# A change to a kernel

A Trainium2 kernel in raw Bass. Each change is traced through the code before it is run; then its result is given, and at the end why.

## The inputs

From the reference program:

~~~python
kernel_name = 'mk_decoder_postln_d1_seqx_r4_9d6765'
~~~

The reference program's inputs, by name, type and shape:

~~~text
x: float32 [16, 256, 256]
ctx_1024: float32 [16, 256, 256]
L0_attn_norm_w: float32 [256]
L0_attn_skip_w: float32 [512, 256]
L0_attn_in_w: float32 [512, 256]
L0_attn_conv_w: float32 [512, 1, 4]
L0_attn_conv_b: float32 [512]
L0_attn_Wd1: float32 [64, 512]
L0_attn_Wd2_w: float32 [512, 64]
L0_attn_Wd2_b: float32 [512]
L0_attn_WB: float32 [16, 512]
L0_attn_WC: float32 [16, 512]
L0_attn_A_log: float32 [512, 16]
L0_attn_W_D: float32 [512]
L0_attn_out_w: float32 [256, 512]
L0_xattn_Wq_w: float32 [256, 256]
L0_xattn_Wq_b: float32 [256]
L0_xattn_Wk_w: float32 [256, 256]
L0_xattn_Wk_b: float32 [256]
L0_xattn_Wv_w: float32 [256, 256]
L0_xattn_Wv_b: float32 [256]
L0_xattn_Wo_w: float32 [256, 256]
L0_xattn_Wo_b: float32 [256]
L0_ffn_gate_w: float32 [15, 256]
L0_ffn_fc1_w: float32 [15, 512, 256]
L0_ffn_fc1_b: float32 [15, 512]
L0_ffn_geglu_mult: float32 [15, 256]
L0_ffn_fc2_w: float32 [15, 256, 256]
L0_ffn_fc2_b: float32 [15, 256]
L0_ffn_s_fc1_w: float32 [1024, 256]
L0_ffn_s_fc1_b: float32 [1024]
L0_ffn_s_geglu_mult: float32 [512]
L0_ffn_s_fc2_w: float32 [256, 512]
L0_ffn_s_fc2_b: float32 [256]
~~~

## The kernel

This version passes the check below. Parts that the changes do not touch are left out, as marked.

~~~python
import numpy as np
import concourse.bass as bass
from concourse import mybir
from contextlib import ExitStack
F32 = mybir.dt.float32
BF16 = mybir.dt.bfloat16
ALU = mybir.AluOpType
ACT = mybir.ActivationFunctionType
AXX = mybir.AxisListType.X
P = 128
B, L, D = 16, 256, 256
T = B * L
TT = L // P
NT = T // P
DC = D // P
EI = 512
EC = EI // P
# ... lines 18 to 21 left out
MB = 4
EB = P // MB
NQ = NS // MB
JB = P // EB
# ... lines 26 to 33 left out
PARTS = 3
# ... lines 35 to 40 left out
NH = 16
DK = D // NH
HC = NH // DC
HG = 4
# ... lines 45 to 47 left out
CTX = 5
# ... lines 49 to 56 left out
        self.eng, self.sem, self.base, self.per, self.n = eng, sem, base, per, 0
    def link(self, ins):
        self.n += 1
        ins.then_inc(self.sem, 1)
        self.eng.wait_ge(self.sem, self.base + self.n)
    def close(self):
        assert self.n == self.per, (self.n, self.per)
def mamba_phase(nc, dram, X, ident, qk):
    with ExitStack() as ctx:
        def sb(name, shape, dt=F32):
            return ctx.enter_context(nc.sbuf_tensor(name, shape, dt))
        def ps(name, shape, dt=F32):
            return ctx.enter_context(nc.psum_tensor(name, shape, dt))
        def sem(name):
            return ctx.enter_context(nc.semaphore(name))
# ... lines 72 to 81 left out
        a_neg = sb("a_neg", [P, EC, NQ, JB])
        conv_diag = sb("conv_diag", [P, EC, TAPS, P])
# ... lines 84 to 91 stand in the diff
        nt2 = sb("nt2", [P, NT])
        xn = sb("xn", [P, TT, D])
        xnT = sb("xnT", [P, DC, L])
# ... lines 95 to 105 left out
        delta_n = [qk.common[1][:, :, :, :].rearrange("p a c t -> p (a c) t").rearrange("p (j c) t -> p j c t", c=2),
# ... lines 107 to 112 left out
        hc = sb("hc", [P, HCS, JB, L])
        y_gated = sb("y_gated", [P, EC, L])
# ... lines 115 to 123 stand in the diff
        dup_dram = nc.dram_tensor("dup_rows", (B, 2, 2, P, 2 * L), F32, kind="Internal").ap()
        bc_dram = nc.dram_tensor("bc_rows", (B, MB, 2 * NQ * L), F32, kind="Internal").ap()
        x_first, x_next, x_in, w_first, w_loaded, w_last = (
            sem(n) for n in ("x_first", "x_next", "x_in", "w_first", "w_loaded", "w_last"))
        delta_first, dx_first = sem("delta_first"), sem("dx_first")
        diag_made, rstd_made, ms_made, root_made, pads_set, init_chain = (
            sem(n) for n in ("diag_made", "rstd_made", "ms_made", "root_made", "pads_set",
                             "init_chain"))
        f_xn, f_tr, f_xnT, f_in, f_xin, f_skip, f_skip_raw, f_conv, f_u = (
            sem("f_" + n) for n in ("xn", "tr", "xnT", "in", "xin", "skip", "skip_raw", "conv", "u"))
        f_db, f_db_sb, f_z, f_zabs, f_zexp, f_zln, f_zcor, f_sp, f_delta, f_dx = (
# ... lines 135 to 137 left out
        delta_dup = [sem(f"delta_dup{j}") for j in range(2)]
        dx_dup = [sem(f"dx_dup{j}") for j in range(2)]
        s_decay, s_inject, s_h, s_hc, s_hc_pool, s_sum, s_sum_pool = (
            sem("s_" + n) for n in ("decay", "inject", "h", "hc", "hc_pool", "sum", "sum_pool"))
        gated, out_done, row_step, root_step, x_made = (
            sem("t_" + n) for n in ("gated", "out", "row_step", "root_step", "x"))
        STATS, MEAN = range(1, 3)
        RES, VAR, LOG, ROOT, VR, VRR, OFF, INV, SHIFT = range(1, 10)
        def row(b, step):
            return b * MEAN + step
# ... lines 148 to 155 left out
        def hc_count(k):
# ... lines 157 to 167 stand in the diff
            return 1 if k == 0 else k // 2 + 2
        ctx_rows = [h_pool[:, j // 2, j % 2 * DC:(j % 2 + 1) * DC, :] for j in range(AHEAD)]
# ... lines 170 to 175 left out
        q_parts = [as_parts(bc_n[0][:, j, 0:PARTS, :]) for j in range(MADE)]
        k_cos, k_sin, k_w = (delta_n[1][:, j, :, :] for j in range(3))
# ... lines 178 to 183 stand in the diff
        CONV_ORDER = (2, 3, 0, 1)
        FIRST, NEXT, REST = slice(0, TT), slice(TT, NT // 4), slice(NT // 4, NT)
        W_FIRST, W_LATER = 4, 8
        @block.sync
        def _(sp):
# ... lines 189 to 192 left out
            for dst, src in ((w_db[:, :, :], dram["db_wT"].rearrange("(c p) r -> p c r", p=P)),
# ... lines 194 to 198 left out
                sp.dma_start(dst, src).then_inc(w_loaded, 16)
# ... lines 200 to 204 left out
            for dst, src in ((k_cos, dram["cosT"].rearrange("(c p) t -> p c t", p=P)),
# ... lines 206 to 218 stand in the diff
                    sp.wait_ge(qk.k_saved, 16 * AHEAD)
# ... lines 220 to 246 left out
            def spread_dx(b, hf):
                if b >= 1:
                    sp.wait_ge(s_inject, inject_count((b - 1) * ITERS + (hf + 1) * ITERS // 2 - 1))
                sp.wait_ge(dx_saved, 16 * (b * 2 + hf + 1))
# ... lines 251 to 258 stand in the diff
                    sp.wait_ge(delta_saved, 16)
                    spread_chunk(delta_n[0], 0, 0, delta_first)
# ... lines 261 to 269 left out
                if b == 0:
                    sp.wait_ge(qk.kr_made, AHEAD)
                    sp.wait_ge(qk.p_k, AHEAD)
                spread_delta(b, 1)
                spread_dx(b, 1)
                if b == 0:
                    sp.wait_ge(qk.k_split, AHEAD)
# ... lines 277 to 282 stand in the diff
                    sp.dma_start(to[i * DK:(i + 1) * DK, c * HC:(c + 1) * HC, :], of_v[:, c, :, part, :]
# ... lines 284 to 289 left out
            for dst, src in ((q_cos, dram["cosT"].rearrange("(c p) t -> p c t", p=P)),
                             (q_sin, dram["sinT"].rearrange("(c p) t -> p c t", p=P)),
# ... lines 292 to 297 stand in the diff
            sp.wait_ge(s_decay, (B - 1) * ITERS + ITERS // 2)
# ... lines 299 to 340 left out
            def link(ins):
                links[0] += 1
                ins.then_inc(qk.chain, 1)
                g.wait_ge(qk.chain, links[0])
# ... lines 345 to 372 left out
        def _(act):
# ... lines 374 to 377 left out
            for n, (dst, src) in enumerate(loads):
                act.dma_start(dst, src).then_inc(w_first if n < 2 else w_loaded, 16)
            act.preload_act_table_set(EXP_LN)
            def root(part, n):
                act.wait_ge(ms_made, n + 1)
# ... lines 383 to 397 stand in the diff
            def take_xin(b, hf):
                act.wait_ge(f_in, b * 2 + hf + 1)
                nc.scalar.activation(xin[:, hf * 2:hf * 2 + 2, TAPS - 1:], (ps_a if hf else ps_b)[:, :, :],
                                     ACT.Copy).then_inc(f_xin, 1)
            def take_skip(b, hf):
                act.wait_ge(f_skip, b * 2 + hf + 1)
                src = ps_h[0][:, hf * 2:hf * 2 + 2, :] if b == 0 else (ps_a if hf else ps_b)[:, :, :]
                nc.scalar.activation(skip_raw[:, hf * 2:hf * 2 + 2, :], src,
                                     ACT.Copy).then_inc(f_skip_raw, 1)
            def silus(b):
# ... lines 408 to 413 left out
                for n, c in enumerate(CONV_ORDER):
                    if n % 2 == 0:
                        act.wait_ge(f_conv, b * 2 + n // 2 + 1)
                    nc.scalar.activation(u[q][:, c, :], (ps_b if c // 2 else ps_a)[:, c % 2, :], ACT.Silu,
                                         bias=conv_b[:, c:c + 1]).then_inc(f_u, 1)
# ... lines 419 to 421 left out
                nc.scalar.activation(skip[q][:, :, :], skip_raw[:, :, :], ACT.Silu).then_inc(f_u, 1)
                if b == 0:
# ... lines 424 to 430 stand in the diff
            def softplus_exp(b, hf):
                at, src = slice(hf * 2, hf * 2 + 2), ps_b if hf else ps_a
# ... lines 433 to 436 left out
                nc.scalar.activation(zabs[:, at, :], src[:, :, :], ACT.Abs, scale=2.0).then_inc(f_zabs, 1)
# ... lines 438 to 515 left out
            def take_k(n):
# ... lines 517 to 520 left out
                last.then_inc(qk.kb_made, 1)
# ... lines 522 to 527 stand in the diff
                act.wait_ge(diag_made, BQ_SCALED)
# ... lines 529 to 567 left out
            for k in range(B * ITERS):
                b, i = divmod(k, ITERS)
                front, entry, tail = b < B - 1, b < B - 2, b > 0
# ... lines 571 to 577 left out
                if front and i in (5, 7):
# ... lines 579 to 584 stand in the diff
                    take_delta(b + 1, 1)
# ... lines 586 to 603 left out
        def _(v):
# ... lines 605 to 639 left out
            v.wait_ge(root_made, EXP_A)
# ... lines 641 to 647 stand in the diff
                    chain.link(nc.vector.tensor_tensor(bo, bo, bo_hi, ALU.subtract))
                    chain.link(nc.vector.tensor_copy(bo_hi, bo))
                    chain.link(nc.vector.scalar_tensor_tensor(bo_rest, bo_hi, ident[0:PARTS, k:k + 1], bo_rest,
                                                              ALU.mult, ALU.add))
# ... lines 652 to 658 stand in the diff
                n, at = b * 2 + hf, slice(hf * 2, hf * 2 + 2)
                v.wait_ge(f_delta, n + 1)
                if n >= 1:
                    v.wait_ge(dx_saved, 16 * n)
                v.wait_ge(f_u, b * (EC + 1) + EC)
                nc.vector.tensor_tensor(dx[:, :, :], (ps_b if hf else ps_a)[:, :, :], u[b % 2][:, at, :],
                                        ALU.mult).then_inc(f_dx, 1)
# ... lines 666 to 723 left out
# ... lines 724 to 729 stand in the diff
# ... lines 730 to 757 left out
        def _(pe):
# ... lines 759 to 795 left out
            def project_db(b):
                pe.wait_ge(f_u, b * (EC + 1) + EC)
                for k in range(EC):
# ... lines 799 to 806 stand in the diff
                                            start=(c == 0), stop=False, skip_group_check=True)
                last.then_inc(f_z, 1)
            def add_softplus(b, hf):
                n, at, dst = b * 2 + hf + 1, slice(hf * 2, hf * 2 + 2), ps_b if hf else ps_a
# ... lines 811 to 843 left out
            def sums(b, i):
# ... lines 845 to 851 left out
                if nq == 0:
                    b, c = (b, c - 1) if c else (b - 1, EC - 1)
                    if b >= 0:
                        two = 2 in POOL_HC[c]
                        add_state(b, c, 3, not two)
# ... lines 857 to 863 stand in the diff
                    for k in range(EC):
                        last = nc.tensor.matmul(ps_y[1][:, s, :], y_gated[:, k, s * P:(s + 1) * P], w_out[:, k, :],
                                                start=False, stop=(k == EC - 1))
                last.then_inc(out_done, 1)
            def project_k(n):
                pe.wait_ge(qk.kr_made, n + 1)
                if n >= 2:
                    pe.wait_ge(qk.kb_made, n - 1)
# ... lines 872 to 875 left out
# ... lines 876 to 881 stand in the diff
                    for s in range(TT):
                        last = nc.tensor.transpose((ps_a, ps_b)[n][:, c, s * P:(s + 1) * P],
                                                   X[:, n * TT + s, c * P:(c + 1) * P], ident[:, :])
                last.then_inc(qk.p_tr, 1)
            def project_q(n):
                pe.wait_ge(qk.roped, 2 * n + 2)
                pe.wait_ge(qk.got, 16 * qk.LOADS)
# ... lines 889 to 910 left out
# ... lines 911 to 916 stand in the diff
# ... lines 917 to 920 left out
            for k in range(B * ITERS):
                b, i = divmod(k, ITERS)
                front, entry, tail = b < B - 1, b < B - 2, b > 0
# ... lines 924 to 930 left out
                if front and i in (0, 1):
# ... lines 932 to 937 stand in the diff
                if front and i in (7, 9):
# ... lines 939 to 953 left out
class FfnWeights:
    def __init__(self, nc, ctx):
        def sb(name, shape, dt=F32):
            return ctx.enter_context(nc.sbuf_tensor(name, shape, dt))
# ... lines 958 to 966 left out
class RouteTable:
    def __init__(self, nc, ctx):
        def sb(name, shape, dt=F32):
            return ctx.enter_context(nc.sbuf_tensor(name, shape, dt))
# ... lines 971 to 976 left out
class SharedExpert:
# ... lines 978 to 980 left out
        self.ps_x, self.ps_u, self.ps_g, self.ps_y = ps_x, ps_u, ps_g, ps_y
# ... lines 982 to 984 left out
    def signals(nc, ctx):
        return [ctx.enter_context(nc.semaphore("s_" + n)) for n in (
# ... lines 987 to 1042 left out
    def down(self, pe, b):
# ... lines 1044 to 1046 left out
        for s in range(TT):
            for k in range(FSC):
                last = self.nc.tensor.matmul(self.ps_y[:, s, :], self.act_T[:, k, s * P:(s + 1) * P],
                                             self.ffn.down[:, k, :], start=(k == 0), stop=(k == FSC - 1))
# ... lines 1051 to 1057 stand in the diff
        def sem(name):
            return ctx.enter_context(nc.semaphore("f_" + name))
# ... lines 1060 to 1068 left out
        self.got, self.chain = sem("got"), sem("chain")
        self.kr_made, self.p_k, self.kb_made, self.k_split, self.k_saved = (
            sem("a_" + n) for n in ("kr_made", "p_k", "kb_made", "k_split", "k_saved"))
        self.p_tr, self.roped, self.p_q, self.q_made, self.q_split, self.q_saved = (
# ... lines 1073 to 1078 stand in the diff
            return ctx.enter_context(nc.sbuf_tensor(name, shape, dt))
        def ps(name, shape, dt=F32):
            return ctx.enter_context(nc.psum_tensor(name, shape, dt))
# ... lines 1082 to 1090 stand in the diff
        krope_a, krope_b = sb("krope_a", [P, DC, L]), sb("krope_b", [P, DC, L])
# ... lines 1092 to 1095 left out
        V = [sb(f"V{j}", [P, TT, NH, 32]) for j in range(2)]
# ... lines 1097 to 1108 left out
        stats, mv, var = sb("a_stats", [P, TT, 6]), sb("a_mv", [P, TT, 2]), sb("a_var", [P, TT])
        ln_var, r0, r1, r2, r3 = (sb(n, [P, TT]) for n in ("a_ln_var", "a_r0", "a_r1", "a_r2", "a_r3"))
# ... lines 1111 to 1119 left out
        ps_m = [ps(f"ps_m{j}", [P, 2, 256]) for j in range(2)]
# ... lines 1121 to 1123 left out
        pads_set, turn_got = sem("a_pads_set"), front.got
        ctx_in = [sem(f"ctx_in{j}") for j in range(CTX)]
        k_saved, q_saved, pool_chain = front.k_saved, front.q_saved, front.chain
        kr_made, k_split, q_split = front.kr_made, front.k_split, front.q_split
        p_k, p_tr, p_q = front.p_k, front.p_tr, front.p_q
# ... lines 1129 to 1135 stand in the diff
            sem("a_" + n) for n in ("row_step", "root_step", "x2_made", "logits_made"))
        ffn_in, down_in = sem("ffn_in"), sem("down_in")
        scaled, late_got = (sem("ffn_" + n) for n in ("scaled", "late_got"))
# ... lines 1139 to 1146 left out
        RES, STATS, MEAN, VAR, ROOT, NEWTON, INV, NORM = range(1, 9)
        def row(b, step):
            return b * NORM + step
# ... lines 1150 to 1152 left out
        def real(b):
            return 0 <= b < B
# ... lines 1155 to 1157 left out
            return b * 2 + 2
# ... lines 1159 to 1168 stand in the diff
                     (ffn.up[:, :, :], dram["s_fc1T"].rearrange("(c p) e -> p c e", p=P)),
# ... lines 1170 to 1182 left out
        def _(sp):
# ... lines 1184 to 1191 stand in the diff
            def stack(b, c, to, of, saved, order):
                sp.wait_ge(saved, 16 * (b + 1))
                if b >= 2:
                    sp.wait_ge(h_t, (b - 2) * NH + (c + 1) * HC)
# ... lines 1196 to 1213 left out
            for q in range(2):
                sp.dma_start(Ks[q][SR:SR + PARTS, :, :].rearrange("a h t -> a (h t)").rearrange("a (n t) -> a n t", t=P),
                             ones_bf[0:PARTS, None, :].to_broadcast([PARTS, NH * L // P, P])).then_inc(late_got, 16)
# ... lines 1217 to 1221 left out
            stack_k(1, 1)
# ... lines 1223 to 1234 stand in the diff
                    move_max(b, 1)
# ... lines 1236 to 1250 left out
            for e in range(NE):
                at = sp.value_load(table.fill_row[0:1, e:e + 1], min_val=0, max_val=NE * REGION * P - P)
                sp.dma_start(slots_dram[bass.ds(at, P), :], ffn.fill[:, :]).then_inc(late_got, 16)
            sp.wait_ge(late_got, LATE + 16 + 16 * NE)
        @block.gpsimd
        def _(g):
            links = [front.LINKS]
            def link(ins):
                links[0] += 1
# ... lines 1260 to 1266 stand in the diff
                for c in range(DC):
                    last = nc.gpsimd.tensor_tensor(krope_b[:, c, :], ctxT[b % CTX][:, 1 - c, :], sin[:, c, :],
                                                   ALU.mult)
                link(last)
                nc.gpsimd.tensor_tensor(krope_a[:, :, :], krope_a[:, :, :], krope_b[:, :, :],
                                        ALU.add).then_inc(kr_made, 1)
# ... lines 1273 to 1335 left out
            g.wait_ge(sent, 16 * NT * TOPK)
        @block.scalar
        def _(act):
            act.preload_act_table_set(EXP_LN)
            def exps(b, h):
                k = b * NH + h
                act.wait_ge(h_t, k + 1)
# ... lines 1343 to 1348 stand in the diff
                    act.wait_ge(q_split, b)
# ... lines 1350 to 1378 left out
            def take_k(b):
# ... lines 1380 to 1384 left out
                last.then_inc(kb_made, 1)
            later = [(dst, src, route_in) for dst, src in route_loads]
# ... lines 1387 to 1395 stand in the diff
            def scale_shared(c):
# ... lines 1397 to 1408 left out
            for b in range(0, B):
# ... lines 1410 to 1415 stand in the diff
                        take_q(2)
# ... lines 1417 to 1419 left out
                    if real(b) and later and h % 3 == 1:
                        dst, src, got = later.pop(0)
                        act.dma_start(dst, src).then_inc(got, 16)
# ... lines 1423 to 1428 left out
                    if real(b - 3) and h == 8:
# ... lines 1430 to 1442 stand in the diff
            act.preload_act_table_set("gelu_and_others")
            act.wait_ge(h_pv, B * HG)
# ... lines 1445 to 1460 left out
        def _(v):
# ... lines 1462 to 1484 left out
            def rope_q(b):
# ... lines 1486 to 1489 left out
                for c in range(DC):
                    last = nc.vector.tensor_tensor(rope_b[:, c, :], ps_m[0][:, 1 - c, :], sin[:, c, :], ALU.mult)
                last.then_inc(roped, 1)
# ... lines 1493 to 1507 stand in the diff
                                    ps_o[:, :, :].rearrange("p g t -> p (g t)")).then_inc(sum_step, 1)
# ... lines 1509 to 1623 left out
            for b in range(ROUNDS.start, B):
                for h in range(NH):
                    if real(b + 1):
                        row_max(b + 1, h)
                    if b == -1 and h == 9:
# ... lines 1629 to 1637 stand in the diff
                        rope_q(3)
                    if b == 0 and h == 8:
                        add_rope(3)
                    if h == 0:
                        if real(b - 4):
# ... lines 1643 to 1653 stand in the diff
                        take_sums(b - 1)
# ... lines 1655 to 1678 left out
                        residual(b - 1)
# ... lines 1680 to 1687 stand in the diff
# ... lines 1688 to 1745 left out
        def _(pe):
# ... lines 1747 to 1758 left out
            def project_k(b):
                pe.wait_ge(kr_made, b + 1)
                pe.wait_ge(roped, b * 2 + 1)
                project(ps_m[0], wk, krope_a, p_k)
# ... lines 1763 to 1775 stand in the diff
                    last = nc.tensor.matmul(ps_m[1][0:PARTS * HC, 0, s * P:(s + 1) * P],
                                            n_parts[:, s, :, :].rearrange("p a h -> p (a h)"), ident_bf[:, :],
                                            start=True, stop=True)
                last.then_inc(p_n, 1)
# ... lines 1780 to 1851 left out
            for b in range(ROUNDS.start, B):
                for h in range(NH):
# ... lines 1854 to 1861 left out
                    if b == 0 and h == 1:
                        pe.wait_ge(n_made, 1)
# ... lines 1864 to 1875 stand in the diff
# ... lines 1876 to 1893 left out
                    if real(b - 1) and h in (7, 8):
                        if h == 7 and real(b + 3):
                            pe.wait_ge(kb_made, b + 4)
# ... lines 1897 to 1923 stand in the diff
# ... lines 1924 to 1929 left out
# ... lines 1930 to 1938 stand in the diff
# ... lines 1939 to 1985 left out
def feed_forward_phase(nc, dram, X, ident, front, ffn, signals, table, weights, lane, slots_dram, y_dram, out):
    with ExitStack() as ctx:
        def sb(name, shape, dt=F32):
            return ctx.enter_context(nc.sbuf_tensor(name, shape, dt))
        def ps(name, shape, dt=F32):
            return ctx.enter_context(nc.psum_tensor(name, shape, dt))
        def sem(name):
            return ctx.enter_context(nc.semaphore(name))
        half = B // 2
        R, AHEAD = 4, 2
# ... lines 1996 to 2031 left out
        var, root, r0, r1, r2, shift = (moments[:, 8 + j, :] for j in range(6))
# ... lines 2033 to 2036 left out
        ps_y = [ps_yy[j][:, 0, :] for j in range(2)]
# ... lines 2038 to 2462 left out
def load_consts(nc, dram, ident):
    with nc.semaphore("ident_in") as got, nc.Block() as block:
# ... lines 2465 to 2468 left out
def build(nc, dram, out):
    slots_dram = nc.dram_tensor("slot_rows", ((NE * REGION + SPARE_TILES) * P, XW), F32,
                                kind="Internal").ap()
    y_dram = nc.dram_tensor("token_results", ((DUMP_TILES + NT * TOPK) * P, D), F32, kind="Internal").ap()
    with ExitStack() as ctx:
        def sb(name, shape, dt=F32):
            return ctx.enter_context(nc.sbuf_tensor(name, shape, dt))
# ... lines 2476 to 2479 left out
        front = QKFront(nc, ctx)
# ... lines 2481 to 2486 left out
def kernel(**inputs):
# ... lines 2488 to 2499 left out
    arrays = {
# ... lines 2501 to 2507 left out
        "sel": _np.tile(_np.eye(EB, dtype=_np.float32), (MB, 1)),
# ... lines 2509 to 2520 left out
        "ctxT": i["ctx_1024"].transpose(0, 2, 1),
# ... lines 2522 to 2528 stand in the diff
    fill[:, D:D + NE] = _np.arange(NE * P, dtype=_np.float32).reshape(NE, P).T
# ... lines 2530 to 2534 left out
    dram = {k: nc.dram_tensor(f"in_{k}", a.shape, _mybir.dt.from_np(a.dtype), kind="ExternalInput").ap()
            for k, a in arrays.items()}
# ... lines 2537 to 2540 left out
~~~

## The check

Each version is built for the chip and then run in the instruction-level simulator with its race detector on. The run must end, and the outputs must be finite and agree with the reference within bounds. A version can fail by a data race, a semaphore race, a deadlock, NaN or inf, wrong values, a read of memory that it has not written, or a refusal by the build. The simulator fills memory that was never written with NaN and refuses most reads of bytes that still belong to an earlier tile. The race detector takes semaphore waits and drains, with what follows from them, as order. Queue order serves between TensorE's matmuls and transposes, except in the row-tile case below; on another engine it does not order a compute instruction's write after an earlier compute instruction's read, whatever the distance. It also counts as data races, when nothing orders them, two engines on one PSUM bank and 32-partition quadrant, reads included; two matmuls from different row tiles of one tiling mode into one bank and quadrant; and two Pool instructions in which different Q7 cores both read or both write the same 16 partitions, the cores being counted from each operand's start partition. A wait on an engine's compute instruction covers its earlier compute instructions. Most reads of SBUF or PSUM bytes last written under another tensor's name are refused, padding included.

## Change 1, to the kernel above

~~~diff
--- before.py
+++ after.py
@@ -84,8 +84,11 @@
         d_diag = sb("d_diag", [P, EC, P])
         sel = sb("sel", [P, EB])
         half_ident = sb("half_ident", [P, P])
-        x_stats = sb("x_stats", [P, NT, 6])
-        x_mv = sb("x_mv", [P, NT, 2])
+        x_rows = sb("x_rows", [P, NT * 8])
+        x_stats = x_rows[:, 0:NT * 6].rearrange("p (t n) -> p t n", n=6)
+        x_mv = x_rows[:, NT * 6:NT * 8].rearrange("p (t n) -> p t n", n=2)
+        v_w = [sb("v_w0", [P, D])[:, :], x_rows[:, :]]
+        bv_cols = sb("bv_cols", [P, DC, PARTS])
         ms = sb("ms", [P, NT])
         rstd = sb("rstd", [P, NT])
         nt1 = sb("nt1", [P, NT])
@@ -115,9 +118,9 @@
         res = sb("res", [P, TT, D])
         stats = sb("stats", [P, TT, 6])
         mv = sb("mv", [P, TT, 2])
-        var, ln_var, r0, vr, vrr, half_off, r2, minus_mean, shift = (
-            sb(n, [P, TT]) for n in ("var", "ln_var", "r0", "vr", "vrr", "half_off", "r2", "minus_mean", "shift"))
-        ln_eps, one_half = sb("ln_eps", [P, 1]), sb("one_half", [P, 1])
+        columns = sb("columns", [P, 10, TT])
+        var, ln_var, r0, vr, vrr, half_off, r2, minus_mean, shift = (columns[:, j, :] for j in range(9))
+        ln_eps, one_half = columns[:, 9, 0:1], columns[:, 9, 1:2]
         ps_h = [ps(f"ps_h{j}", [P, JB, L]) for j in range(2)]
         ps_y = [ps(f"ps_y{j}", [P, 2, L]) for j in range(2)]
         ps_a, ps_b = ps("ps_a", [P, 2, L]), ps("ps_b", [P, 2, L])
@@ -157,11 +160,16 @@
             return k + 1 - pool_upto[k + 1]
         def pool_count(k):
             return pool_upto[k + 1]
+        def db_count(b):
+            return max(1, 2 * b)
+        def v_count(b):
+            return min(2 * b + 3, 2 * B)
+        BIAS_MADE = 4
         DIAG, W_D2, A_MADE = range(1, 4)
-        BO_STEPS = 9
+        BO_STEPS = 10
         BQ_SCALED = A_MADE + BO_STEPS + 1
         EXP_A = 3
-        K_LOADS = 7
+        K_LOADS = 9
         def roots_at(n):
             return n * 2 + (n > 0)
         def inject_count(k):
@@ -178,6 +186,7 @@
         q_cos, q_sin, q_w, later_w = (qk.common[0][:, j // 2, j % 2 * DC:(j % 2 + 1) * DC, :] for j in range(4))
         q_turned, q_roped = [xnT[:, :, :], xn[:, :, :]], [zexp[:, 0:DC, :], zabs[:, 0:DC, :]]
         q_rows, q_rope_b = [zln[:, j * DC:(j + 1) * DC, :] for j in range(MADE)], zexp[:, DC:2 * DC, :]
+        v_ctx, v_out, wo_first = xn, xnT, delta_n[1][:, JB - 1, :, :]
         bo, bo_rest = res[0:PARTS, 0, :], res[0:PARTS, 1, :]
         bo_hi = y_gated[0:PARTS, 0, 0:D // 2].bitcast(BF16)
         block = ctx.enter_context(nc.Block())
@@ -206,13 +215,15 @@
                              (k_sin, dram["sinT"].rearrange("(c p) t -> p c t", p=P)),
                              (ctx_rows[0], dram["ctxT"][0].rearrange("(c p) t -> p c t", p=P)),
                              (k_w, dram["WkT"].rearrange("(c p) e -> p c e", p=P)),
+                             (wo_first, dram["WoT"].rearrange("(c p) e -> p c e", p=P)),
+                             (bv_cols[:, :, :], dram["bv_cols"]),
                              (qk.bk[:, :], dram["bk"]),
                              (qk.bq[:, :], dram["bq"]),
                              (ctx_rows[1], dram["ctxT"][1].rearrange("(c p) t -> p c t", p=P))):
                 sp.dma_start(dst, src).then_inc(qk.got, 16)
             sp.dma_start(w_out[:, :, :], dram["out_wT"].rearrange("(c p) d -> p c d", p=P)).then_inc(w_last, 16)
             def spread_bc(b):
-                sp.wait_ge(f_db_sb, b + 1)
+                sp.wait_ge(f_db_sb, db_count(b))
                 sp.dma_start(bc_dram[b].rearrange("m (r t) -> (m r) t", t=L), db[DD:DD + NBC, :]).then_inc(bc_saved, 16)
                 sp.wait_ge(bc_saved, 16 * (b + 1))
                 if b == 1:
@@ -251,8 +262,22 @@
                 for m in range(MB):
                     sp.dma_start(dx_n[hf][m * EB:(m + 1) * EB, :, :, :].rearrange("p j c t -> p j (c t)"),
                                  dup_dram[b, 1, hf].rearrange("(j e) r -> e j r", j=JB)).then_inc(dx_dup[hf], 16)
+            def save_v(b):
+                sp.wait_ge(f_db_sb, v_count(b))
+                sp.dma_start(qk.v_dram[b], v_out[:, :, :].rearrange("p s d -> p (s d)")).then_inc(qk.v_saved, 16)
+            def load_ctx(b):
+                if b == 0:
+                    sp.wait_ge(ms_made, 3)
+                    for k in range(DC):
+                        sp.dma_start(v_w[k], dram["WvT"][k * P:(k + 1) * P, :]).then_inc(w_last, 16)
+                sp.wait_ge(f_tr, min(b + 2, B))
+                if b >= 1:
+                    sp.wait_ge(f_db, v_count(b - 1))
+                sp.dma_start(v_ctx[:, :, :], dram["ctxT"][b].rearrange("(c p) t -> p c t", p=P)).then_inc(w_last, 16)
             for b in range(B):
                 spread_bc(b)
+                if b >= 1:
+                    save_v(b - 1)
                 save_delta(b, 0)
                 save_dx(b, 0)
                 if b == 0:
@@ -277,6 +302,7 @@
                     for n in range(AHEAD):
                         sp.dma_start(qk.k_dram[n], k_parts[n].rearrange("p c a t -> p (c a t)")
                                      ).then_inc(qk.k_saved, 16)
+                load_ctx(b)
             def stack(to, c, of, order):
                 of_v = of[0].rearrange("(h d) (c a t) -> d c h a t", d=DK, c=DC, a=PARTS)
                 for i, part in enumerate(order):
@@ -292,6 +318,7 @@
                              (q_w, dram["WqT"].rearrange("(c p) e -> p c e", p=P)),
                              (later_w, dram["WkT"].rearrange("(c p) e -> p c e", p=P))):
                 sp.dma_start(dst, src).then_inc(qk.got, 16)
+            save_v(B - 1)
             sp.wait_ge(s_inject, inject_count((B - 1) * ITERS + ITERS // 2 - 1))
             for c in range(DC):
                 stack(qk.Ks, c, qk.k_dram, K_ORDER)
@@ -383,15 +410,24 @@
                 nc.scalar.activation(nt2[:, part], ms[:, part], ACT.Ln).then_inc(root_made, 1)
                 act.wait_ge(root_made, roots_at(n) + 1)
                 nc.scalar.activation(nt2[:, part], nt2[:, part], ACT.Exp, scale=-0.5).then_inc(root_made, 1)
+            def take_v(b):
+                act.wait_ge(f_db, v_count(b))
+                if b >= 1:
+                    act.wait_ge(qk.v_saved, 16 * b)
+                nc.scalar.activation(v_out[:, :, :], ps_b[:, :, :], ACT.Copy).then_inc(f_db_sb, 1)
             def norm_x(b):
                 if b >= 1:
                     act.wait_ge(f_tr, b)
+                if b >= 2:
+                    act.wait_ge(f_db, v_count(b - 2))
                 for s in range(TT):
                     t = b * TT + s
                     last = nc.scalar.activation(xn[:, s, :], X[:, t, 0:D], ACT.Copy, scale=rstd[:, t:t + 1])
                 last.then_inc(f_xn, 1)
             def scale_xT(b):
                 act.wait_ge(f_tr, b + 1)
+                if b >= 2:
+                    act.wait_ge(qk.v_saved, 16 * (b - 1))
                 for c in range(DC):
                     last = nc.scalar.activation(xnT[:, c, :], ps_a[:, c, :], ACT.Copy, scale=norm_w[:, c:c + 1])
                 last.then_inc(f_xnT, 1)
@@ -424,7 +460,7 @@
                     take_db(0)
                 act.preload_act_table_set(EXP_LN)
             def take_db(b):
-                act.wait_ge(f_db, b + 1)
+                act.wait_ge(f_db, db_count(b))
                 if b >= 1:
                     act.wait_ge(bc_saved, 16 * b)
                 nc.scalar.activation(db[0:DD + NBC, :], ps_a[0:DD + NBC, 0, :], ACT.Copy).then_inc(f_db_sb, 1)
@@ -522,6 +558,8 @@
             def take_turned_q(n):
                 act.wait_ge(qk.p_tr, n + 1)
                 act.wait_ge(f_skip, B * 2)
+                act.wait_ge(f_db, v_count(B - 1))
+                act.wait_ge(qk.v_saved, 16 * B)
                 nc.scalar.activation(q_turned[n], (ps_a, ps_b)[n][:, :, :], ACT.Copy).then_inc(f_xnT, 1)
             def take_q(n):
                 act.wait_ge(qk.p_q, n + 1)
@@ -579,6 +617,8 @@
                     softplus_exp(b + 1, (i - 5) // 2)
                 if front and i == 8:
                     take_delta(b + 1, 0)
+                if i == 5:
+                    take_v(b)
                 if front and i in (6, 8):
                     softplus_log(b + 1, (i - 6) // 2)
                 if front and i == 10:
@@ -641,7 +681,9 @@
             nc.vector.tensor_scalar(a_neg[:, :, :, :], a_neg[:, :, :, :], -1.0, A_LEAST, ALU.mult,
                                     ALU.min).then_inc(diag_made, 1)
             def split_bo():
+                v.wait_ge(pads_set, BIAS_MADE)
                 chain = Chain(v, diag_made, A_MADE, BO_STEPS)
+                chain.link(nc.vector.tensor_tensor(bo, bo, ps_y[0][0:PARTS, 0, :], ALU.add))
                 chain.link(nc.vector.tensor_copy(bo_hi, bo))
                 chain.link(nc.vector.tensor_scalar(bo_rest, bo_hi, ident[0:PARTS, 0:1], None, ALU.mult))
                 for k in range(1, PARTS):
@@ -652,7 +694,6 @@
                 chain.link(nc.vector.tensor_copy(qk.bo_parts, bo_rest))
                 chain.close()
             mean_square(NEXT, 1)
-            split_bo()
             refine(NEXT, 1)
             mean_square(REST, 2)
             def make_dx(b, hf):
@@ -724,6 +765,7 @@
             for n in range(AHEAD):
                 v.wait_ge(qk.kb_made, n + 1)
                 split(k_rows[n], k_parts[n], 18 + 4 * n, qk.k_split)
+            split_bo()
             make_dx(0, 1)
             v.wait_ge(qk.kr_made, AHEAD)
             v.wait_ge(qk.p_k, AHEAD)
@@ -799,8 +841,28 @@
                     last = nc.tensor.matmul(ps_a[0:DD + NBC, 0, :], w_db[:, k, :], u[b % 2][:, k, :],
                                             start=(k == 0), stop=(k == EC - 1))
                 last.then_inc(f_db, 1)
+            def project_v(b):
+                pe.wait_ge(w_last, 16 * (DC + b + 2))
+                if b < B - 1:
+                    pe.wait_ge(f_u, (b + 1) * (EC + 1) + 2)
+                else:
+                    pe.wait_ge(f_delta, B * 2)
+                    pe.wait_ge(f_dx, B * 2)
+                for s in range(TT):
+                    for k in range(DC):
+                        last = nc.tensor.matmul(ps_b[:, s, :], v_ctx[:, k, s * P:(s + 1) * P], v_w[k],
+                                                start=(k == 0), stop=(k == DC - 1))
+                last.then_inc(f_db, 1)
+            def project_bias():
+                pe.wait_ge(qk.got, 16 * K_LOADS)
+                for k in range(DC):
+                    last = nc.tensor.matmul(ps_y[0][0:PARTS, 0, :], bv_cols[:, k, :], wo_first[:, k, :],
+                                            start=(k == 0), stop=(k == DC - 1))
+                last.then_inc(pads_set, 1)
             def half_z(b, hf):
-                pe.wait_ge(f_db_sb, b + 1)
+                pe.wait_ge(f_db_sb, db_count(b))
+                if hf == 1 and b >= 1:
+                    pe.wait_ge(f_db_sb, v_count(b - 1))
                 for c in range(2):
                     at = (hf * 2 + c) * P
                     last = nc.tensor.matmul((ps_b if hf else ps_a)[:, c, :], w_d2[:, at:at + P], db[:, :],
@@ -857,7 +919,6 @@
                         if two:
                             add_state(b, c, 2, True)
             def project_out(b):
-                pe.wait_ge(w_last, 16)
                 pe.wait_ge(gated, (b + 1) * EC)
                 for s in range(TT):
                     nc.tensor.matmul(ps_y[1][:, s, :], ident[:, :], X[:, b * TT + s, 0:D], start=True, stop=False)
@@ -876,6 +937,7 @@
                 last.then_inc(qk.p_k, 1)
             def turn_q(n):
                 pe.wait_ge(x_made, n + 1)
+                pe.wait_ge(f_db_sb, v_count(B - 1))
                 pe.wait_ge(f_delta, B * 2)
                 pe.wait_ge(f_dx, B * 2)
                 for c in range(DC):
@@ -911,6 +973,7 @@
             add_softplus(0, 0)
             project_k(0)
             project_k(1)
+            project_bias()
             add_softplus(0, 1)
             transposes(1)
             for hf in range(2):
@@ -932,6 +995,8 @@
                     conv(b + 1, i + 1)
                 if front and i == 1:
                     conv(b + 1, 3)
+                if i == 4:
+                    project_v(b)
                 if front and i == 5:
                     half_z(b + 1, 0)
                     half_z(b + 1, 1)
@@ -1051,7 +1116,7 @@
         last.then_inc(self.down_done, 1)
 AHEAD, MADE = 2, 2
 class QKFront:
-    LINKS, LOADS = AHEAD + MADE, AHEAD + 9
+    LINKS, LOADS = AHEAD + MADE, AHEAD + 11
     def __init__(self, nc, ctx):
         def sb(name, shape, dt=F32):
             return ctx.enter_context(nc.sbuf_tensor(name, shape, dt))
@@ -1073,6 +1138,8 @@
             sem("a_" + n) for n in ("p_tr", "roped", "p_q", "q_made", "q_split", "q_saved"))
         self.q_dram = nc.dram_tensor("q_rows", (B, P, DC * PARTS * L), BF16, kind="Internal").ap()
         self.k_dram = nc.dram_tensor("k_rows", (B, P, DC * PARTS * L), BF16, kind="Internal").ap()
+        self.v_dram = nc.dram_tensor("v_rows_of", (B, P, TT * D), F32, kind="Internal").ap()
+        self.v_saved = sem("v_saved")
 def attention_phase(nc, dram, X, ident, front, ffn, signals, table, slots_dram):
     with ExitStack() as ctx:
         def sb(name, shape, dt=F32):
@@ -1082,9 +1149,9 @@
         def sem(name):
             return ctx.enter_context(nc.semaphore(name))
         cos, sin, wq, wk = (front.common[0][:, j // 2, j % 2 * DC:(j % 2 + 1) * DC, :] for j in range(4))
-        wv, wo = sb("wv", [P, DC, D]), sb("wo", [P, DC, D])
+        wo = sb("wo", [P, DC, D])
         bq, bk = front.bq, front.bk
-        bv = sb("bv", [P, D])
+        v_rows = sb("v_rows", [P, TT, D])
         ident_bf = sb("ident_bf", [P, P], BF16)
         ctxT = [sb(f"ctxT{j}", [P, DC, L]) for j in range(CTX)]
         rope_a, rope_b = sb("rope_a", [P, DC, L]), sb("rope_b", [P, DC, L])
@@ -1129,7 +1196,7 @@
         kb_made, roped, q_made = front.kb_made, front.roped, front.q_made
         qk_in, n_in = front.stacked, [sem(f"n_in{c}") for c in range(DC)]
         n_split = sem("a_n_split")
-        p_v, p_n, p_w, p_x2, p_l = (sem("p_" + n) for n in ("v", "n", "w", "x2", "l"))
+        p_n, p_w, p_x2, p_l = (sem("p_" + n) for n in ("n", "w", "x2", "l"))
         h_s, h_max, h_t, h_exp, h_pv = (sem("h_" + n) for n in ("s", "max", "t", "exp", "pv"))
         v_made, n_made, sum_step, o_made = (sem("a_" + n) for n in ("v_made", "n_made", "sum_step", "o_made"))
         row_step, root_step, x2_made, logits_made = (
@@ -1159,10 +1226,8 @@
         COUNTS = ps_m[1][:, 0, 0:48].rearrange("p (i e) -> p i e", e=16)[:, :, 0:NE]
         ROUNDS = range(-1, B + 4)
         SCALES = 6
-        late_loads = ((wv[:, :, :], dram["WvT"].rearrange("(c p) e -> p c e", p=P)),
-                      (bv[:, :], dram["bv"].to_broadcast([P, D])))
         out_loads = ((wo[:, :, :], dram["WoT"].rearrange("(c p) e -> p c e", p=P)),)
-        LATE = 16 * (len(late_loads) + 2)
+        LATE = 16 * 2
         PADS = 5
         TURN = 16 * front.LOADS
         ffn_loads = ((ffn.fill[:, :], dram["fill"]),
@@ -1184,8 +1249,11 @@
             ctx_v = dram["ctxT"].rearrange("b (c p) t -> b p c t", p=P)
             def load_ctx(b):
                 if b >= CTX:
-                    sp.wait_ge(p_v, b - CTX + 1)
+                    sp.wait_ge(kr_made, b - CTX + 1)
                 sp.dma_start(ctxT[b % CTX][:, :, :], ctx_v[b]).then_inc(ctx_in[b % CTX], 16)
+            def load_v(b):
+                sp.wait_ge(v_made, b)
+                sp.dma_start(v_rows[:, :, :].rearrange("p s d -> p (s d)"), front.v_dram[b]).then_inc(front.v_saved, 16)
             def save_parts(b, made, parts, to, saved):
                 sp.wait_ge(made, b + 1)
                 sp.dma_start(to[b], parts[:, :, :, :].rearrange("p c a t -> p (c a t)")).then_inc(saved, 16)
@@ -1223,12 +1291,13 @@
             move_max(0, 1)
             for dst, src in out_loads:
                 sp.dma_start(dst, src).then_inc(turn_got, 16)
-            load_ctx(1)
             load_ctx(4)
+            load_v(1)
             save_k(2)
             save_q(2)
             for b in range(0, ROUNDS.stop):
                 if b >= 1 and real(b + 1):
+                    load_v(b + 1)
                     stack_q(b + 1, 1)
                     stack_k(b + 1, 1)
                 if b >= 1 and real(b):
@@ -1260,7 +1329,7 @@
                 ins.then_inc(pool_chain, 1)
                 g.wait_ge(pool_chain, links[0])
             def k_rope(b):
-                g.wait_ge(ctx_in[b % CTX], 16 * (b // CTX + 1))
+                g.wait_ge(ctx_in[b % CTX], 16 * (b // CTX + (b % CTX >= AHEAD)))
                 if b >= 1:
                     g.wait_ge(p_k, b)
                 nc.gpsimd.tensor_tensor(krope_a[:, :, :], ctxT[b % CTX][:, :, :], cos[:, :, :], ALU.mult)
@@ -1343,6 +1412,14 @@
                 if k >= 2 * HG and h % HG == 0:
                     act.wait_ge(h_pv, (k - 2 * HG) // HG + 1)
                 nc.scalar.activation(expT[:, h % (2 * HG), :, :], ps_t[h % 2][:, :, :], ACT.Exp).then_inc(h_exp, 1)
+            def take_v(b):
+                act.wait_ge(front.v_saved, 16 * (B + b + 1))
+                if b == 0:
+                    act.wait_ge(pads_set, PADS)
+                if b >= 2:
+                    act.wait_ge(h_pv, (b - 1) * HG)
+                nc.scalar.activation(V[b % 2][:, :, :, 0:DK], v_rows[:, :, :].rearrange("p s (h d) -> p s h d", h=NH),
+                                     ACT.Copy).then_inc(v_made, 1)
             def take_q(b):
                 act.wait_ge(p_q, b + 1)
                 if b >= 1:
@@ -1387,9 +1464,8 @@
             later += [(dst, src, ffn_in) for dst, src in ffn_loads] + [(dst, src, down_in) for dst, src in down_loads]
             ctx_v = dram["ctxT"].rearrange("b (c p) t -> b p c t", p=P)
             act.dma_start(ctxT[2][:, :, :], ctx_v[2]).then_inc(ctx_in[2], 16)
-            act.dma_start(ctxT[0][:, :, :], ctx_v[0]).then_inc(ctx_in[0], 16)
-            for dst, src in late_loads:
-                act.dma_start(dst, src).then_inc(late_got, 16)
+            act.wait_ge(front.v_saved, 16 * B)
+            act.dma_start(v_rows[:, :, :].rearrange("p s d -> p (s d)"), front.v_dram[0]).then_inc(front.v_saved, 16)
             act.dma_start(ctxT[3][:, :, :], ctx_v[3]).then_inc(ctx_in[3], 16)
             def scale_rows(rows, factor):
                 return nc.scalar.activation(rows, rows, ACT.Copy, scale=factor)
@@ -1410,6 +1486,8 @@
                 for h in range(NH):
                     if real(b):
                         exps(b, h)
+                    if b == 0 and h == 0:
+                        take_v(0)
                     if b == 0 and h == 1:
                         take_k(2)
                     if b == 0 and h == 2:
@@ -1430,13 +1508,15 @@
                         take_mask(b - 3)
                     if real(b + 1) and h == 11:
                         take_max(b + 1, 0)
+                    if real(b + 1) and h == 12:
+                        take_v(b + 1)
                     if real(b - 2) and h == 13:
                         take_x2T(b - 2)
                     if real(b - 1) and h == 13:
                         layernorm_root(b - 1)
                     if real(b - 2) and h == 15:
                         take_logits(b - 2)
-            act.wait_ge(p_v, B)
+            act.wait_ge(kr_made, B)
             shared.take_xT(act, 0)
             take_mask(B - 3)
             layernorm_root(B - 1)
@@ -1493,15 +1573,6 @@
             def add_rope(b):
                 v.wait_ge(roped, b * 2 + 1)
                 nc.vector.tensor_tensor(rope_a[:, :, :], rope_a[:, :, :], rope_b[:, :, :], ALU.add).then_inc(roped, 1)
-            def take_v(b):
-                v.wait_ge(p_v, b + 1)
-                if b >= 2:
-                    v.wait_ge(h_pv, (b - 1) * HG)
-                for s in range(TT):
-                    last = nc.vector.tensor_tensor(
-                        V[b % 2][:, s, :, 0:DK], ps_m[0][:, s, :].rearrange("p (h d) -> p h d", h=NH),
-                        bv[:, :].rearrange("p (h d) -> p h d", h=NH), ALU.add)
-                last.then_inc(v_made, 1)
             def take_sums(b):
                 v.wait_ge(h_pv, (b + 1) * HG)
                 nc.vector.transpose(sums[:, :, :].rearrange("p g t -> p (g t)"),
@@ -1629,9 +1700,6 @@
                         rope_q(2)
                     if b == -1 and h == 10:
                         add_rope(2)
-                    if b == 0 and h == 4:
-                        v.wait_ge(late_got, LATE)
-                        take_v(0)
                     if b == 0 and 4 <= h < 4 + PARTS:
                         split_q(2, h - 4)
                     if b == 0 and h == 7:
@@ -1643,11 +1711,11 @@
                             take_slots(b - 4)
                         if real(b - 3):
                             pick_top(b - 3)
+                        if b >= 1 and real(b + 3):
+                            add_rope(b + 3)
                     if h == 1:
                         if real(b - 3):
                             pick_index(b - 3)
-                        if b >= 1 and real(b + 3):
-                            add_rope(b + 3)
                         if real(b - 2):
                             newton(b - 2)
                     if real(b - 1) and h == 2:
@@ -1680,8 +1748,6 @@
                     if real(b - 1) and h == 10:
                         row_stats(b - 1)
                     if h == 11:
-                        if real(b + 1) and b >= 0:
-                            take_v(b + 1)
                         if real(b - 1):
                             row_mean(b - 1)
                     if real(b - 1) and h == 12:
@@ -1763,13 +1829,6 @@
             def project_q(b):
                 pe.wait_ge(roped, b * 2 + 2)
                 project(ps_m[1], wq, rope_a, p_q)
-            def project_v(b):
-                pe.wait_ge(ctx_in[b % CTX], 16 * (b // CTX + 1))
-                for s in range(TT):
-                    for k in range(DC):
-                        last = nc.tensor.matmul(ps_m[0][:, s, :], ctxT[b % CTX][:, k, s * P:(s + 1) * P], wv[:, k, :],
-                                                start=(k == 0), stop=(k == DC - 1))
-                last.then_inc(p_v, 1)
             def turn_max(b, c):
                 pe.wait_ge(n_split, b * DC + c + 1)
                 for s in range(TT):
@@ -1864,12 +1923,8 @@
                         project_q(2)
                     if real(b - 1) and h == 1:
                         weigh(b - 1, HG - 1)
-                    if b == 0 and h == 3:
-                        pe.wait_ge(late_got, LATE)
+                    if b == 0 and h == 6:
                         pe.wait_ge(kb_made, 3)
-                        project_v(0)
-                    if b == 0 and h == 6:
-                        pe.wait_ge(v_made, 1)
                         turn_x(3)
                     if b == 0 and h == 8:
                         project_k(3)
@@ -1897,27 +1952,17 @@
                         if h == 7 and not real(b + 3):
                             pe.wait_ge(x2_made, b - 2)
                         project_out(b - 1, h - 7)
-                    if b >= 0 and real(b + 1) and h == 10:
-                        if real(b - 1):
-                            pe.wait_ge(row_step, row(b - 1, RES))
-                        elif real(b + 3):
-                            pe.wait_ge(kb_made, b + 4)
-                        project_v(b + 1)
                     if real(b + 1) and h == (12 if b == -1 else 11 if b == 0 else 10):
                         if b == -1:
                             pe.wait_ge(pads_set, PADS)
+                            pe.wait_ge(late_got, LATE)
                         elif real(b + 3):
                             pe.wait_ge(q_made, b + 4)
                         elif real(b):
                             pe.wait_ge(n_made, b * DC + 2)
                         turn_max(b + 1, 0)
                     if real(b - 2) and h == 13:
-                        if real(b + 1):
-                            pe.wait_ge(v_made, b + 2)
-                        elif real(b - 1):
-                            pe.wait_ge(row_step, row(b - 1, RES))
-                        else:
-                            pe.wait_ge(x2_made, b - 2)
+                        pe.wait_ge(row_step, row(b - 1, RES))
                         turn_x2(b - 2)
                     if real(b - 3) and h == 13:
                         if real(b + 1):
@@ -1930,9 +1975,9 @@
                     if b >= 0 and real(b + 4) and h == 15:
                         if real(b - 2):
                             pe.wait_ge(x2_made, b - 1)
-                        elif real(b + 1):
-                            pe.wait_ge(v_made, b + 2)
-                        elif real(b + 3):
+                        elif real(b - 1):
+                            pe.wait_ge(row_step, row(b - 1, RES))
+                        else:
                             pe.wait_ge(kb_made, b + 4)
                         turn_x(b + 4)
                     if real(b - 2) and h == 15:
@@ -2522,7 +2567,8 @@
         "WqT": i["L0_xattn_Wq_w"].T, "WkT": i["L0_xattn_Wk_w"].T, "WvT": i["L0_xattn_Wv_w"].T,
         "WoT": pair_heads(i["L0_xattn_Wo_w"].T), "bo": i["L0_xattn_Wo_b"][None],
         "bq": col(i["L0_xattn_Wq_b"]), "bk": col(i["L0_xattn_Wk_b"]),
-        "bv": i["L0_xattn_Wv_b"][None],
+        "bv_cols": _np.repeat(i["L0_xattn_Wv_b"].reshape(DC, 2, HG, DK).transpose(0, 2, 1, 3).reshape(DC, P).T[:, :, None],
+                              PARTS, 2),
         "cosT": cos.T, "sinT": _np.concatenate([-sin.T[:D // 2], sin.T[D // 2:]]),
     }
     fill = _np.zeros((P, XW), _np.float32)
~~~

### Trace

1. Hunks in order.
 - Mamba buffers: `x_rows` [P,256] holds `x_stats` and `x_mv`. `v_w`, `bv_cols` and `columns` (10 × TT) are new.
 - Counts: `db_count`, `v_count`, `BIAS_MADE = 4`, `BO_STEPS` 9→10, `K_LOADS` 7→9. Aliases: `v_ctx = xn`, `v_out = xnT`, `wo_first`.
 - SP: two more `qk.got` loads; `spread_bc` count; `save_v`, `load_ctx` on `w_last` and `qk.v_saved`.
 - ACT: `take_v`, plus waits in `norm_x`, `scale_xT`, `take_db`, `take_turned_q`.
 - DVE: `split_bo` moved and given a PSUM add.
 - PE: `project_v` on `ps_b`, `project_bias` on `ps_y[0]`, waits in `half_z` and `turn_q`; `project_out` loses `w_last`.
 - Front: `LOADS` +2, `v_dram`, `v_saved`.
 - Attention: `wv`, `bv`, `p_v` and `project_v` go; `v_rows`, `load_v` and an ACT `take_v` come. `ctx_in` counts, `LATE`, the `ps_m[0]` waits and the place of `add_rope` change. Host: `bv_cols`.

2. Shapes. NT = 4096/128 = 32, so `x_rows` has 256 columns = D, with splits 0:192 and 192:256. `v_w[1]` takes WvT rows 128..255. `wo_first` is `delta_n[1][:, 3]`, shape [P,2,256]; `k_cos`, `k_sin` and `k_w` take j = 0..2, so block 3 is separate. The host `bv_cols` is (2,2,4,16) transposed to (2,4,2,16), then [128,2], repeated to [128,2,3]. It matches the tile. All are legal fp32 matmul operands.

3. Does `x_rows` get overwritten while statistics are live? `load_ctx(0)` waits `ms_made` 3, which the third `mean_square` gives. The statistics end there, since the roots read `ms`.

4. `f_db` by hand. PE gives db0 = 1, db1 = 2, v0 = 3, db2 = 4, v1 = 5. `db_count(0..2)` = 1, 2, 4 and `v_count(0,1)` = 3, 5. Last: 16 of each give 32 = `v_count(15)`; `v_count(14)` = 31. This needs `project_db(b+1)` ahead of `project_v(b)`. `half_z(b+1)` at i = 5 needs the db result, so the db call comes earlier; its exact line is left out. ACT gives `f_db_sb` the same sequence.

5. Can the wait in `half_z(b+1, 1)` for `v_count(b)` deadlock? ACT at i = 5 runs `softplus_exp(b+1, 0)` and then `take_v(b)`. The first needs `half_z(b+1, 0)`, already issued by PE. The second needs `project_v(b)` at i = 4. Both precede the blocked instruction, so there is no cycle.

6. `w_last`: w_out 16, two v_w loads 32, ctx 0 16: total 64 = 16·(2+0+2). For b = 1, 80. `load_ctx(b)` waits `f_db >= v_count(b-1)`, so the next increment is issued only after the preceding wait passed and every wait takes the full total. That meets the Trainium skill's DMA page warning about intermediate counts. `project_out(0)` comes after `project_v(0)` on PE, which waited 64; w_out is covered.

7. `xn` as `v_ctx`: `load_ctx(0)` waits `f_tr` 2, so transposes(1) has read it. `norm_x(2)` waits `f_db` 3. For b = 14 and 15 `f_tr` 16 is used and no norm follows. `xnT` as `v_out`: `take_v(b)` follows `project_v(b)` on PE, after the projections of b+1. `scale_xT(b+2)` waits `v_saved` 16(b+1). `take_v(b+1)` waits the same. `take_turned_q` waits 16·16 and `f_db` 32.

8. `ps_b`: with CONV_ORDER 2,3,0,1 the first two SiLUs read `ps_b`, so `f_u >= 5(b+1)+2` frees it. For b = 15 `f_delta` 32 and `f_dx` 32 cover it. `half_z(.,1)` and `turn_q` wait for `take_v`. The place of `turn_q` is left out; before i = 4 of the last trip it would block. No printed line puts it there.

9. SP order: `load_ctx(b)` follows `spread_dx(b,1)`, which needs injects of b−1 only. `save_v(b-1)` needs `take_v(b-1)` from the preceding trip. Neither waits on later SP work.

10. `project_bias` reads `wo_first`, while SP's `spread_delta(0,1)` waits `p_k` 2, which is before the bias matmuls. Is this a race? `spread_delta(0,1)` also needs delta of half 1, and `add_softplus(0,1)` is issued on PE after `project_bias`. Its completion covers the bias through delta and the save. Closed. The got totals agree: 9 K loads, plus 4 q loads = 13 = AHEAD+11.

11. `split_bo`: 1 + 1 + 1 + 3·2 − 2 for k = 1, 2, plus the last copies; against the old constant, exactly one link was added and the constant rose by one. `BQ_SCALED` follows. The other `pads_set` increments and the first `ps_y[0]` sum are in lines left out. State sums need DVE scans, issued after `split_bo`. The DVE add takes one PSUM input, which is legal.

12. Is the bias algebra right? Softmax weights sum to one, so bv passes through to Wo and joins `bo`. Head order (c, g, r, d) gives partition 32g+16r+d, which fits `pair_heads` and 32-wide V strips. The split of `bo` now includes it.

13. Attention V: the ACT DMA after `v_saved` 256 gives 272, and `take_v(0)` waits 16·17 = 272. `load_v(1)` waits `v_made` 1, giving 288. `load_v(2)` in the b = 1 trip waits `v_made` 2. `take_v(1)` at (0, 12) writes V[1]; for b = 2 it waits `h_pv` 4. Pads are waited once at `PADS`. `v_rows` has one load in flight.

14. `ctx_in`: slots 0 and 1 now load first for b = 5 and 6: 16·(1+0) = 16. b = 2 gives 16, b = 7 gives 32. Reuse waits `kr_made` b−4, issued after the Pool reads were linked. `LATE` = 32 equals the two ones loads, and the PE waits it before `turn_max(0,0)`.

15. `ps_m[0]`: `turn_x2(b-2)` waits `row(b-1, RES)`. At b = 17 that would be 129 against 128 reachable, but the PE loop ends at b = 15, giving row(14,1) = 113. `turn_x(b+4)`: b = 0 waits `kb_made` 4, b = 1 the residual, later `x2_made`. `turn_x(3)` at h = 6 waits `kb_made` 3. Each earlier reader is covered.

16. `add_rope(b+3)` moves to h = 0. Its `rope_q` for b ≥ 1 is in lines left out; `turn_x` at h = 15 of the preceding trip leaves room for it ahead.

17. Weighing: every printed count balances. The riskiest new access is the DMA into `delta_n[1]` over `wo_first`, closed by `add_softplus(0,1)` following `project_bias()`. Residual risk lies in lines left out (`turn_q`, `pads_set`, `rope_q`). The forecast is a pass.

Verdict before the run: it passes the check (chance of passing: 70 in 100).

### Result

The version passed the check.

## Why change 1 passed

A near version deadlocked:

~~~text
DeadlockException: Deadlock detected!
simulate(): machine quiescent with 24 timeline(s) still parked — deadlock:
  core 0 I-10487: parked on SemWait { wait: SyncWait { sync_type: semaphore, id: 185, ant_name: Some("ctx_in0"), wait_mode: sem_ge_imm, wait_value: Some(32), wait_reg: None }, receive_overhead_ns: 8 }
  core 0 I-11556: parked on SemWait { wait: SyncWait { sync_type: semaphore, id: 200, ant_name: Some("h_t"), wait_mode: sem_ge_imm, wait_value: Some(36), wait_reg: None }, receive_overhead_ns: 8 }
[cut]
~~~

From that version to this one (the hunks that bear on the fault; 18 others are left out):

~~~diff
--- before.py
+++ after.py
@@ -1328,5 +1330,5 @@
                 g.wait_ge(pool_chain, links[0])
             def k_rope(b):
-                g.wait_ge(ctx_in[b % CTX], 16 * (b // CTX + 1))
+                g.wait_ge(ctx_in[b % CTX], 16 * (b // CTX + (b % CTX >= AHEAD)))
                 if b >= 1:
                     g.wait_ge(p_k, b)
~~~

The place that could most easily have broken is `k_rope` in the attention phase. The change drops the loads of `ctxT[0]` for b = 0 and of `ctxT[1]` for b = 1, so slots 0 and 1 are first filled for b = 5 and b = 6. Each is one load short of the old count.

The near version kept `16 * (b // CTX + 1)`. At b = 5 that asks `ctx_in0` for 32, while `load_ctx(5)` has given 16. The next increment, from `load_ctx(10)`, waits `kr_made` 6, which `k_rope(5)` itself gives. The message names exactly this: `ctx_in0`, value 32. The parked wait on `h_t` 36 matches `exps(2, 3)` (k = 35) and is likely downstream.

The passing line `16 * (b // CTX + (b % CTX >= AHEAD))` gives 16 for b = 5 and 6, 16 for b = 2 and 32 for b = 7 and 10. The 32 at b = 10 is reached after `load_ctx(10)`.

The rule, from the code and the message: a wait must not exceed the increments that can arrive before it. In the kernel before the change the extra loads supplied the missing 16.

On a chip. No chip run of this version is shown, and a pass in the simulator leaves that open.

The trace in hindsight. Step 14 decided it: "16·(1+0) = 16" for b = 5, the value the near version got wrong. Step 17 still ranked `wo_first` as the riskiest access.

Step 9 is false in "needs injects of b−1 only": `spread_dx` also has `sp.wait_ge(dx_saved, 16 * (b * 2 + hf + 1))`. Step 11's "1 + 1 + 1 + 3·2 − 2" gives 7, with unspecified "last copies"; the printed links are 3 + 3·2 + 1 = 10, equal to `BO_STEPS`.

Steps 4, 6, 8, 11 and 16 leaned on left-out lines for the db call, `project_out`, `turn_q`, `pads_set` and `rope_q`; the pass settles these for the simulator.

To carry over. When a change removes the first loads of some slots in a rotating buffer, recount every wait on those slots' semaphores per slot, at each slot's new first use and first reuse.
